# A change to a kernel

A Trainium2 kernel in raw Bass. Each change is traced through the code before it is run; then its result is given, and at the end why.

## The inputs

From the reference program:

~~~python
kernel_name = 'mk_flamingo_gated_d1_seqx_r4_1c551d'
~~~

The reference program's inputs, by name, type and shape:

~~~text
x: float32 [32, 128, 256]
ctx_768: float32 [32, 128, 192]
g_xattn: float32 [1]
g_ffn: float32 [1]
L0_xattn_Wq: float32 [256, 1024]
L0_xattn_Wk: float32 [192, 1024]
L0_xattn_Wv: float32 [192, 1024]
L0_xattn_Wo: float32 [1024, 256]
L0_xattn_bo: float32 [256]
L0_ffn_gate_w: float32 [8, 256]
L0_ffn_fc1_w: float32 [8, 1024, 256]
L0_ffn_fc1_b: float32 [8, 1, 1024]
L0_ffn_fc2_w: float32 [8, 1024, 256]
L0_ffn_fc2_b: float32 [8, 1, 256]
~~~

## The kernel

This version passes the check below. Parts that the changes do not touch are left out, as marked.

~~~python
import concourse.bass as bass
from concourse import mybir
from contextlib import ExitStack
P = 128
B, S, D, DE = 32, 128, 256, 192
HEADS, DH = 16, 64
INNER = HEADS * DH
E, H = 8, 1024
N = B * S
CAP = 2 * ((N + E - 1) // E)
EPS = 1e-5
SCALE = 1.0 / 8.0
GB = 4
NG = B // GB
TOK = GB * S
NP = HEADS // 2
DK = D // P
HALF = INNER // 2
R2 = DE - P
HK = H // P
EH = CAP // P
W = D + 2
# ... lines 23 to 26 left out
def pass_gate(eng, sem):
    eng.sem_inc(sem, 1)
# ... lines 29 to 33 left out
        self.n += 1
        return self.n
    def after(self, n=None):
        self.eng.wait_ge(self.sem, self.base + (self.n if n is None else n))
    def enter(self, base):
        self.base, self.n = base, 0
STEPS = NG * NP
MISC = {2: ["O0", "O1"], 4: ["XA", "XB"], 5: ["LG"], 6: ["PR"]}
def misc_of(u):
# ... lines 43 to 49 stand in the diff
    x_v = x.rearrange("b p d -> p b d")
    out_v = out.rearrange("b p d -> p b d")
    out_rows = out.rearrange("b p d -> (b p) d")
    with ExitStack() as keep:
        def sem(name):
            return keep.enter_context(nc.semaphore(name))
        fixed = keep.enter_context(nc.sbuf_tensor("fixed", [P, W + 2], f32))
        blank, tanh_g = fixed[:, 0:W], fixed[:, W:W + 2]
        running = keep.enter_context(nc.sbuf_tensor("running", [P, 2, GB + 1, E], f32))
        ident = keep.enter_context(nc.sbuf_tensor("ident", [P, P], f32))
        first = keep.enter_context(nc.sbuf_tensor("first", [P, E, EH], f32))
        keep.enter_context(nc.sbuf_tensor("round_up", [P, ROUND_UP], f32))
        w1_raw = keep.enter_context(nc.sbuf_tensor("w1_raw", [P, DK, H], f32))
        w2_raw = keep.enter_context(nc.sbuf_tensor("w2_raw", [P, HK, D], f32))
        w1_split = [keep.enter_context(nc.sbuf_tensor(f"w1_split{n}", [P, DK, H], mybir.dt.float32r)) for n in range(2)]
        w2_split = [keep.enter_context(nc.sbuf_tensor(f"w2_split{n}", [P, HK, D], mybir.dt.float32r)) for n in range(2)]
        s_e0_lo = sem("e0_lo")
        shared = (s_e0_lo, first, blank, running, tanh_g, ident, w1_raw, w2_raw, w1_split, w2_split)
# ... lines 68 to 72 left out
def keep_warm(nc, bank, lhsT, rhs, count):
    for _ in range(count):
        nc.tensor.matmul(bank[:, 0:rhs.shape[-1]], lhsT, rhs, start=True, stop=True)
def load_expert(sp, fc1T, fc2, e, w1_raw, w2_raw, done_sem):
    sp.dma_start(w1_raw[:, :, :], fc1T[bass.ds(e, 1), :, :].rearrange("o (k p) h -> p (o k) h", p=P)).then_inc(done_sem, 16)
    sp.dma_start(w2_raw[:, :, :], fc2[bass.ds(e, 1), :, :].rearrange("o (k p) d -> p (o k) d", p=P)).then_inc(done_sem, 16)
def attention(nc, ctx, block, sem, x_v, out_v, disp, ctxT, g_x, g_f, wq, wk, wv, wo, bo, gateT, fc1T, fc2, shared):
    f32, f32r, i32, u32 = mybir.dt.float32, mybir.dt.float32r, mybir.dt.int32, mybir.dt.uint32
    ALU, ACT, AX = mybir.AluOpType, mybir.ActivationFunctionType, mybir.AxisListType.X
    def sb(name, shape, dt=f32):
        return ctx.enter_context(nc.sbuf_tensor(name, shape, dt))
    s_e0_lo, first, blank, running, tanh_g, ident, w1_raw, w2_raw, w1_split, w2_split = shared
    (wq_h, wq_l), (wo_h, wo_l) = w1_split, w2_split
    wk_h, wk_l, wk_d = (sb(n, [P, INNER], f32r) for n in ("wk_h", "wk_l", "wk_d"))
# ... lines 87 to 95 left out
    xn2T = work[:, 1024:2048].rearrange("p (k t) -> p k t", k=DK)
    rows = sb("rows", [P, 3, GB, D])
    xn, xr, x1 = (rows[:, n] for n in range(3))
# ... lines 99 to 102 left out
    aT_h, aT_l = sb("aT_h", [P, NP, TOK], f32r), sb("aT_l", [P, NP, TOK], f32r)
    packed = sb("packed", [P, GB, W])
    xn2 = packed[:, :, 0:D]
    flat_packed = packed.rearrange("p b w -> p (b w)")
    wv_raw, wk_raw = [work[:, 0:INNER], flat_rows[:, 1]], [flat_rows[:, 2], flat_packed[:, 0:INNER]]
    tri, ones, iota = (sb(n, [P, P]) for n in ("tri", "ones", "iota"))
    bias_o = sb("bias_o", [P, D])
    gate_sb = sb("gate_sb", [P, DK, E])
    stats1, mv1, rstd1 = sb("stats1", [P, GB, 6]), sb("mv1", [P, GB, 2]), sb("rstd1", [P, GB])
    stats2, mv2, rstd2 = sb("stats2", [P, GB, 6]), sb("mv2", [P, GB, 2]), sb("rstd2", [P, GB])
    var1, var2, mhalf = sb("var1", [P, GB]), sb("var2", [P, GB]), sb("mhalf", [P, GB])
# ... lines 114 to 116 left out
    logits, top, topi = sb("logits", [P, GB, E]), sb("top", [P, GB, E]), sb("topi", [P, GB, E], u32)
    choice = sb("choice", [P, 2, GB])
    mask = sb("mask", [P, 2, GB, E])
    gdiff = sb("gdiff", [P, GB])
    place, loc, late, slot = sb("place", [P, 3, GB, E]), sb("loc", [P, 3, GB]), sb("late", [P, 2, GB]), sb("slot", [P, 2, GB])
    ranks = sb("ranks", [P, 2 * 2 * GB * E])
    slots = sb("slots", [P, 2, GB], u32)
    token = sb("token", [P, GB])
    rank = sb("rank", [P, E, EH])
    lower_half = sb("lower_half", [P, 1])
    def ps(name):
        return ctx.enter_context(nc.psum_tensor(name, [P, TOK], f32))
    key_bank, value_bank, query_bank, out_bank = ps("key_bank"), ps("value_bank"), ps("query_bank"), ps("out_bank")
    score = [ps("score0"), ps("score1")]
    probT = [ps("probT0"), ps("probT1")]
    (
        s_consts, s_wo_in, s_c_in, s_x_in, s_xr_in, s_small_in, s_w_hi,
        s_w_lo, s_tanh, s_bias_o, s_blank, s_q_ready, s_k_ready, s_v_ready, s_s_ready, s_pt_ready,
        s_av_ready, s_o_ready, s_xt_ready, s_lg_ready, s_pr_ready, s_packed, s_f_ready, s_at_hi,
        s_f_hi, s_q_done, s_k_done, s_v_done, s_pt_done0, s_pt_done1, s_at_split, s_f_split, s_negmax,
# ... lines 137 to 143 stand in the diff
        "av_ready", "o_ready", "xt_ready", "lg_ready", "pr_ready", "packed", "f_ready", "at_hi",
        "f_hi", "q_done", "k_done", "v_done", "pt_done0", "pt_done1", "at_split", "f_split", "negmax",
# ... lines 146 to 163 stand in the diff
    def _(sp):
        def load_x(g, dst, done_sem):
            sp.dma_start(rows[:, dst], x_v[:, bass.ds(g * GB, GB), :]).then_inc(done_sem, 16)
        def load_ctx(g):
            cols = bass.ds(g * TOK, TOK)
            sp.dma_start(c_raw[:, 0, :], ctxT[0:P, cols]).then_inc(s_c_in, 16)
            sp.dma_start(c_raw[0:R2, 1, :], ctxT[P:DE, cols]).then_inc(s_c_in, 16)
            sp.dma_start(c_raw[R2:P, 1, :], ctxT[P:DE, cols]).then_inc(s_c_in, 16)
        load_x(0, 0, s_x_in)
        load_ctx(0)
        def load_kv(w, dst, half, done_sem):
            cols = slice(half * HALF, (half + 1) * HALF)
# ... lines 176 to 178 left out
        for half in range(2):
            cols = slice(half * HALF, (half + 1) * HALF)
            load_kv(wv, wv_raw[half], half, s_wv_in[half])
            sp.dma_start(w1_raw[:, :, cols], wq[:, cols].rearrange("(k p) n -> p k n", p=P)).then_inc(s_wq_in[half], 16)
            load_kv(wk, wk_raw[half], half, s_wk_in[half])
        for k, (src, n) in enumerate(((g_x, 0), (g_f, 1))):
            sp.dma_start(tanh_g[:, n:n + 1], src.rearrange("(o n) -> o n", o=1).to_broadcast([P, 1])).then_inc(s_small_in, 16)
        sp.dma_start(bias_o[:, :], bo.rearrange("(o n) -> o n", o=1).to_broadcast([P, D])).then_inc(s_small_in, 16)
        sp.dma_start(gate_sb[:, :, :], gateT.rearrange("(k p) e -> p k e", p=P)).then_inc(s_small_in, 16)
        sp.dma_start(w2_raw[:, :, :], wo.rearrange("(j p) n -> p j n", p=P)).then_inc(s_wo_in, 16)
        def iteration(g, nxt, has_prev):
# ... lines 190 to 195 left out
            if has_prev:
                if not isinstance(g, int) or g > 1:
                    sp.wait_ge(s_o_done, 2 * g - 2)
                load_x(g - 1, 1, s_xr_in)
                store(g - 1, g)
        def store(g, whole):
            sp.wait_ge(s_stats2, whole)
            sp.dma_start(out_v[:, bass.ds(g * GB, GB), :], x1).then_inc(s_x1_out, 16)
# ... lines 204 to 207 left out
        sp.dma_start(disp.rearrange("(t p) w -> p t w", p=P),
                     blank[:, :].unsqueeze(1).to_broadcast([P, E * CAP // P, W])).then_inc(s_blank_out, 16)
        sp.wait_ge(s_w_lo, 2)
        sp.wait_ge(s_w_rest, 4)
        load_expert(sp, fc1T, fc2, 0, w1_raw, w2_raw, s_e0_in)
        iteration(1, 2, True)
        for g in range(2, NG - 1):
            iteration(g, g + 1, True)
# ... lines 216 to 222 stand in the diff
        sp.wait_ge(s_c_in, 48 * NG)
    @block.gpsimd
    def _(pool):
        me = Steps(pool, s_pool_self)
        me.mark(nc.gpsimd.memset(ident[:, :], 0.0))
        me.mark(nc.gpsimd.memset(tri[:, :], 1.0))
        nc.gpsimd.memset(ones[:, :], 1.0)
        nc.gpsimd.memset(lower_half[:, :], 0.0)
# ... lines 231 to 233 left out
        nc.gpsimd.affine_select(out=ident[:, :], in_=ident[:, :], compare_op=ALU.not_equal, fill=1.0, base=0,
# ... lines 235 to 240 left out
        nc.gpsimd.iota(rank[:, :, :], pattern=[[0, E], [P, EH]], base=0, channel_multiplier=1,
# ... lines 242 to 244 left out
        nc.gpsimd.memset(blank[:, D + 1:W], 0.0).then_inc(s_blank, 1)
# ... lines 246 to 248 left out
        pool.sem_inc(s_consts, 1)
        def copy(out_, in_):
            return nc.gpsimd.tensor_scalar(out_, in_, 1.0, 0.0, ALU.mult, ALU.add)
        def rstd(var_mv, var, r, ready, value, out_sem, b=slice(0, GB)):
            pool.wait_ge(ready, value)
            pass_gate(pool, s_pool_gate)
            me.mark(nc.gpsimd.tensor_scalar(var[:, b], var_mv[:, b, 1], EPS, None, ALU.add))
            me.after()
            nc.gpsimd.tensor_tensor(r[:, b], var[:, b], mhalf[:, b], ALU.pow).then_inc(out_sem, 1)
        def split_ctx(n):
# ... lines 259 to 261 left out
            if n == 0:
                pool.wait_ge(s_c0_hi, 1)
# ... lines 264 to 273 left out
        def split(pieces):
# ... lines 275 to 283 left out
            pool.sem_inc(s_w_rest, 1)
        cols, whole = slice(HALF, INNER), slice(0, P)
        pool.wait_ge(s_wv_in[1], 48)
        split([(wv_h[:, cols], wv_l[:, cols], wv_raw[1][:, 0:HALF], whole), (wv_d[:, cols], wv_e[:, cols], wv_raw[1][:, HALF:INNER], slice(R2, P))])
        pool.wait_ge(s_wq_in[1], 16)
        split([(wq_h[:, k, cols], wq_l[:, k, cols], w1_raw[:, k, cols], whole) for k in range(DK)])
        pool.wait_ge(s_wk_in[1], 48)
        split([(wk_h[:, cols], wk_l[:, cols], wk_raw[1][:, 0:HALF], whole), (wk_d[:, cols], wk_e[:, cols], wk_raw[1][:, HALF:INNER], slice(0, R2))])
        pool.wait_ge(s_wo_in, 16)
        split([(wo_h[:, j, :], wo_l[:, j, :], w2_raw[:, j, :], whole) for j in range(NP)])
        def add_bias(g):
            pool.wait_ge(s_xr_in, 16 * g)
            pool.wait_ge(s_bias_o, 1)
            for b in range(GB):
                last = nc.gpsimd.tensor_tensor(xr[:, b, :], xr[:, b, :], bias_o[:, :], ALU.add)
            last.then_inc(s_xr_ready, 1)
        def dispatch(g):
            pool.wait_ge(s_disp_done, g)
            pass_gate(pool, s_pool_gate)
            me.mark(nc.gpsimd.tensor_scalar(token[:, :], token[:, :], float(TOK), None, ALU.add))
# ... lines 304 to 309 stand in the diff
            pass_gate(pool, s_pool_gate)
            for j in range(2):
                if j == 1 and g < NG:
                    pool.wait_ge(s_disp, 16 * GB * (2 * g - 1))
                for b in range(GB):
                    pool.indirect_dma_start(
                        out=disp[:, :], out_offset=bass.IndirectOffsetOnAxis(ap=slots[:, j, b:b + 1], axis=0),
                        in_=packed[:, b, :], in_offset=None,
                        bounds_check=E * CAP - 1, oob_is_err=False).then_inc(s_disp, 16)
        def dispatched(g):
# ... lines 320 to 323 left out
            pool.sem_inc(s_disp_done, 1)
        def iteration(g, has_prev, has_next):
            if has_prev:
                add_bias(g)
            if has_next:
                rstd(mv1, var1, rstd1, s_stats1, g + 2, s_rstd1)
            if has_prev:
                rstd(mv2, var2, rstd2, s_stats2, g, s_rstd2)
            else:
                split_ctx(1)
            if g < NG - 2:
                pool.wait_ge(s_k_ready, NP * (g + 1))
                split_ctx(g + 2)
            if g == NG - 1:
                add_bias(NG)
            if has_prev:
# ... lines 340 to 347 stand in the diff
        for g in range(NG):
            iteration(g, g > 0, g < NG - 1)
        finish()
    @block.tensor
    def _(pe):
        mm = nc.tensor.matmul
        pe.wait_ge(s_consts, 1)
        def query(u):
            c = slice((u % NP) * P, (u % NP + 1) * P)
            pe.wait_ge(*query_bank_free(u))
            if u % NP == 0:
                pe.wait_ge(s_f_split, 2 * (u // NP) + 2)
            if u == 0:
                pe.wait_ge(s_w_lo, 2)
            if u == NP // 2:
                pe.wait_ge(s_w_rest, 2)
            for k in range(DK):
                mm(query_bank[:, :], wq_h[:, k, c], xT_h[:, k, :], start=(k == 0), stop=False)
                mm(query_bank[:, :], wq_h[:, k, c], xT_l[:, k, :], start=False, stop=False)
                last = mm(query_bank[:, :], wq_l[:, k, c], xT_h[:, k, :], start=False, stop=(k == DK - 1))
            last.then_inc(s_q_ready, 1)
        def keys_main(i):
            g, j = divmod(i, NP)
            c = slice(j * P, (j + 1) * P)
            if i == 0:
                pe.wait_ge(s_v_done, V_AHEAD)
# ... lines 374 to 384 left out
        def keys_rest(i):
            g, j = divmod(i, NP)
            c = slice(j * P, (j + 1) * P)
            mm(key_bank[:, :], wk_e[0:R2, c], c_d[g % 2][0:R2, :], start=False, stop=True).then_inc(s_k_ready, 1)
# ... lines 389 to 400 left out
        def values_rest(bank, i):
# ... lines 402 to 404 left out
            mm(bank[:, :], c_t[g % 2][R2:P, keys], wv_e[R2:P, cols], start=False, stop=True).then_inc(s_v_ready, 1)
        def front(bank, k):
            for b in range(GB):
                last = nc.tensor.transpose(bank[:, b * P:(b + 1) * P], xn[:, b, k * P:(k + 1) * P], ident[:, :])
            last.then_inc(s_f_ready, 1)
        def transpose_probs(w):
            for hh in range(2):
                pe.wait_ge(s_p_ready, 2 * w + hh + 1)
                pe.wait_ge((s_pt_done0, s_pt_done1)[hh], w)
                for b in range(GB):
                    last = nc.tensor.transpose(probT[hh][:, b * P:(b + 1) * P], probs[w % 2][:, hh * GB + b, :], ident[:, :])
                last.then_inc(s_pt_ready, 1)
        def weigh_values(w):
            g, j = divmod(w, NP)
            bank = attended_bank(w)
            pe.wait_ge(s_v_done, NP * g + GB * (j // GB + 1))
            pe.wait_ge(s_pt_done0, w + 1)
            pe.wait_ge(s_pt_done1, w + 1)
            for b in range(GB):
                for hh in range(2):
                    cols = slice((j % 4) * P + hh * DH, (j % 4) * P + (hh + 1) * DH)
                    last = mm(bank[hh * DH:(hh + 1) * DH, b * P:(b + 1) * P], v_sb[:, j // 4, b, cols],
                              pT[:, hh, b * P:(b + 1) * P], start=True, stop=True)
            last.then_inc(s_av_ready, 1)
        def scores(u):
            pe.wait_ge(s_q_done, u + 1)
            pe.wait_ge(s_k_done, u + 1)
            pe.wait_ge(s_exp, 2 * u)
            for b in range(GB):
                for hh in range(2):
                    r, t = slice(hh * DH, (hh + 1) * DH), slice(b * P, (b + 1) * P)
                    last = mm(score[hh][:, t], q_sb[r, t], k_sb[u % 2][r, t], start=True, stop=True)
                    if b == GB - 1:
                        last.then_inc(s_s_ready, 1)
        def project_out(bank, g, b0):
            pe.wait_ge(s_w_rest, 4)
            pe.wait_ge(s_at_split, 8 * g - 1)
            for i in range(2):
                o, t = bank[:, i * D:(i + 1) * D], slice((b0 + i) * P, (b0 + i + 1) * P)
                for j in range(NP):
                    if i == 0 and j == NP - 1:
                        pe.wait_ge(s_at_split, 8 * g)
                    mm(o, aT_h[:, j, t], wo_h[:, j, :], start=(j == 0), stop=False)
                    mm(o, aT_h[:, j, t], wo_l[:, j, :], start=False, stop=False)
                    last = mm(o, aT_l[:, j, t], wo_h[:, j, :], start=False, stop=(j == NP - 1))
            last.then_inc(s_o_ready, 1)
        def misc(kind, bank, g):
# ... lines 452 to 461 stand in the diff
                pe.wait_ge(s_xb_done, g)
                for b in range(GB):
                    for k in range(DK):
# ... lines 465 to 470 stand in the diff
                mm(bank[:, 0:64], tri[:, :], flat, start=True, stop=True)
                mm(bank[:, 64:128], ones[:, :], flat, start=True, stop=True).then_inc(s_pr_ready, 1)
            else:
                if kind == "FA":
                    pe.wait_ge(s_xn_ready, g + 2)
                front(bank, 0 if kind == "FA" else 1)
        keep_warm(nc, key_bank, ident[:, :], ident[:, :], 16)
        pe.wait_ge(s_xn_ready, 1)
        front(query_bank, 0)
        front(out_bank, 1)
        pe.wait_ge(s_w_lo, 1)
        for i, bank in ((0, value_bank), (1, key_bank)):
            values_main(bank, i)
            values_rest(bank, i)
        def step(u):
# ... lines 486 to 489 left out
            if u == 0:
                keys_main(0)
                keys_rest(0)
                pe.wait_ge(s_v_done, 1)
                values_main(value_bank, i)
                keys_main(1)
            else:
                if u + 1 < STEPS:
                    keys_main(u + 1)
                if i < STEPS:
                    pe.wait_ge(s_v_done, i)
                    values_main(value_bank, i)
            if kinds:
                pe.wait_ge(s_q_done, u + 1)
                misc(kinds[0], query_bank, u // NP)
            if kinds[1:]:
                pe.wait_ge(s_at_split, w)
                misc(kinds[1], out_bank, u // NP)
            if u + 1 < STEPS:
                keys_rest(u + 1)
            if i < STEPS:
                values_rest(value_bank, i)
            scores(u)
            if w >= 0:
                if kinds[1:]:
                    pe.wait_ge(*misc_done(kinds[1], u // NP))
                else:
                    pe.wait_ge(s_at_split, w)
                weigh_values(w)
# ... lines 519 to 548 stand in the diff
    @block.scalar
    def _(act):
        def high(out_, in_, scale=1.0):
            return nc.scalar.activation(out_, in_, ACT.Copy, scale=scale)
        act.wait_ge(s_c_in, 48)
        high(c_h[0][:, :], c_raw[:, 0, :])
        high(c_t[0][:, :], c_raw[:, 1, :]).then_inc(s_c0_hi, 1)
        act.wait_ge(s_wv_in[0], 48)
        high(wv_h[:, 0:HALF], wv_raw[0][:, 0:HALF])
        high(wv_d[:, 0:HALF], wv_raw[0][:, HALF:INNER]).then_inc(s_w_hi, 1)
        for k in range(DK):
            act.wait_ge(s_f_ready, k + 1)
            high(xT_h[:, k, :], (query_bank, out_bank)[k][:, :]).then_inc(s_f_hi, 1)
        act.wait_ge(s_wq_in[0], 16)
        high(wq_h[:, :, 0:HALF], w1_raw[:, :, 0:HALF]).then_inc(s_w_hi, 1)
        act.wait_ge(s_wk_in[0], 48)
        high(wk_h[:, 0:HALF], wk_raw[0][:, 0:HALF])
        high(wk_d[:, 0:HALF], wk_raw[0][:, HALF:INNER]).then_inc(s_w_hi, 1)
        act.wait_ge(s_small_in, 64)
        nc.scalar.activation(tanh_g[:, :], tanh_g[:, :], ACT.Tanh).then_inc(s_tanh, 1)
        def attention_high(w):
            act.wait_ge(s_av_ready, w + 1)
            high(aT_h[:, w % NP, :], attended_bank(w)[:, :]).then_inc(s_at_hi, 1)
        def exponentials(w, hh):
            act.wait_ge(s_negmax, 2 * w + 1 + hh)
            for b in range(GB):
                c = hh * GB + b
                last = nc.scalar.activation(probs[w % 2][:, c, :], score[hh][:, b * P:(b + 1) * P], ACT.Exp,
                                            bias=negmax[:, w % 2, c:c + 1], accum_out=sums[:, w % 2, c:c + 1])
            last.then_inc(s_exp, 1)
        def keys_out(i):
            act.wait_ge(s_k_ready, i + 1)
            high(k_sb[i % 2][:, :], key_bank[:, :]).then_inc(s_k_done, 1)
        def values_out(i):
            g, n = divmod(i, NP)
            act.wait_ge(s_v_ready, i + 1)
            if g > 0 and n % GB == 0:
                act.wait_ge(s_av_ready, NP * (g - 1) + GB * (n // GB + 1))
            high(v_sb[:, n // GB, n % GB, :], value_bank[:, :]).then_inc(s_v_done, 1)
        def step(u):
# ... lines 589 to 596 left out
            high(q_sb[:, :], query_bank[:, :], SCALE).then_inc(s_q_done, 1)
            if "XA" in kinds:
                act.wait_ge(s_xt_ready, 2 * g - 1)
                high(xn2T[:, 0, :], query_bank[:, :]).then_inc(s_xa_done, 1)
            if "PR" in kinds:
                act.wait_ge(s_gdiff, g)
                nc.scalar.activation(packed[:, :, D + 1], gdiff[:, :], ACT.Exp).then_inc(s_gexp, 1)
            if "FA" in kinds:
                for k in range(DK):
                    act.wait_ge(s_f_ready, 2 * g + 3 + k)
                    high(xT_h[:, k, :], (query_bank, out_bank)[k][:, :]).then_inc(s_f_hi, 1)
            if u == 0:
                keys_out(0)
            if u + 1 < STEPS:
                keys_out(u + 1)
            if u + V_AHEAD < STEPS:
                values_out(u + V_AHEAD)
        def finish():
            attention_high(STEPS - 3)
            for hh in range(2):
                exponentials(STEPS - 1, hh)
            attention_high(STEPS - 2)
            attention_high(STEPS - 1)
            act.wait_ge(s_e0_in, 32)
            high(wq_h[:, :, :], w1_raw[:, :, :]).then_inc(s_e0_hi, 1)
# ... lines 622 to 628 stand in the diff
            high(wo_h[:, :, :], w2_raw[:, :, :]).then_inc(s_e0_hi, 1)
        for u in range(STEPS):
            step(u)
        finish()
    @block.vector
    def _(dve):
        me = Steps(dve, s_dve_self)
        V = nc.vector
        def low(out_, full, high_):
            return V.tensor_tensor(out_, full, high_.bitcast(f32), ALU.subtract)
        def row_stats(src, st, batches):
            for b in batches:
                last = me.mark(V.bn_stats(st[:, b, :], src[:, b, :]))
            return last
        def stats(src, st, mv, out_sem):
            whole_stats(row_stats(src, st, range(GB)), st, mv, out_sem)
        def whole_stats(n, st, mv, out_sem, batches=range(GB)):
            me.after(n)
            pass_gate(dve, s_dve_gate)
            for b in batches:
                last = V.bn_aggr(mv[:, b, :], st[:, b, :])
            last.then_inc(out_sem, 1)
        def normalise(dst, src, mv, r, out_sem, batches=range(GB)):
            for b in batches:
                last = V.tensor_scalar(dst[:, b, :], src[:, b, :], mv[:, b, 0:1], r[:, b:b + 1], ALU.subtract, ALU.mult)
            last.then_inc(out_sem, 1)
# ... lines 655 to 658 left out
        def low_kv(raw, l, h, d, e, r):
            low(l[:, 0:HALF], raw[:, 0:HALF], h[:, 0:HALF])
            low(e[r, 0:HALF], raw[r, HALF:INNER], d[r, 0:HALF]).then_inc(s_w_lo, 1)
        def first_values(b, bank):
            dve.wait_ge(s_v_ready, b + 1)
            V.tensor_copy(v_sb[:, 0, b, :], bank[:, :]).then_inc(s_v_done, 1)
        dve.wait_ge(s_w_hi, 1)
        low_kv(wv_raw[0], wv_l, wv_h, wv_d, wv_e, slice(R2, P))
        for k in range(DK):
            dve.wait_ge(s_f_hi, k + 1)
            low(xT_l[:, k, :], (query_bank, out_bank)[k][:, :], xT_h[:, k, :]).then_inc(s_f_split, 1)
        dve.wait_ge(s_w_hi, 2)
        low(wq_l[:, :, 0:HALF], w1_raw[:, :, 0:HALF], wq_h[:, :, 0:HALF]).then_inc(s_w_lo, 1)
        first_values(0, value_bank)
        dve.wait_ge(s_w_hi, 3)
        low_kv(wk_raw[0], wk_l, wk_h, wk_d, wk_e, slice(0, R2))
        first_values(1, key_bank)
        dve.wait_ge(s_tanh, 1)
        V.tensor_scalar(bias_o[:, :], bias_o[:, :], tanh_g[:, 0:1], None, ALU.mult).then_inc(s_bias_o, 1)
        def route_masks(g):
            pass_gate(dve, s_dve_gate)
            for b in range(GB):
                n = me.mark(V.max(top[:, b, :], logits[:, b, :]))
            me.after(n)
            n = me.mark(V.tensor_tensor(gdiff[:, :], top[:, :, 1], top[:, :, 0], ALU.subtract))
            for b in range(GB):
                n = me.mark(V.max_index(topi[:, b, :], top[:, b, :], logits[:, b, :]))
# ... lines 686 to 696 stand in the diff
            dve.wait_ge(s_pr_done, g)
            pr = ranks[:, :].rearrange("p (w j b e) -> p w j b e", w=2, j=2, b=GB)
            for b in range(GB):
                n = me.mark(V.tensor_tensor(running[:, :, b + 1, :], pr[:, 1, :, b, :], running[:, :, b, :], ALU.add))
                me.after(n)
        def route_slots(g):
            pr = ranks[:, :].rearrange("p (w j b e) -> p w j b e", w=2, j=2, b=GB)
            n = me.mark(V.tensor_tensor(place[:, 0:2], pr[:, 0], running[:, :, 0:GB, :], ALU.add))
            n = me.mark(V.tensor_tensor(place[:, 2], mask[:, 1], running[:, 0, GB, :].unsqueeze(1).to_broadcast([P, GB, E]),
                                        ALU.mult))
            me.after(n)
            n = me.mark(V.tensor_tensor(place[:, 0:2], place[:, 0:2], mask[:, :, :, :], ALU.mult))
            me.after(n)
            n = me.mark(V.tensor_reduce(loc[:, :, :], place[:, :, :, :], axis=AX, op=ALU.add))
            n = me.mark(V.tensor_scalar(slot[:, 0, :], choice[:, 0, :], float(CAP), None, ALU.mult))
            n = me.mark(V.tensor_scalar(slot[:, 1, :], choice[:, 1, :], float(CAP), float(CAP - 1), ALU.mult, ALU.add))
            me.after(n)
            n = me.mark(V.tensor_tensor(loc[:, 2, :], loc[:, 2, :], loc[:, 1, :], ALU.add))
# ... lines 715 to 720 left out
            V.tensor_tensor(slots[:, :, :], slot[:, :, :], late[:, :, :], ALU.add).then_inc(s_slot_ready, 1)
        def attention_low(w):
            dve.wait_ge(s_at_hi, w + 1)
            low(aT_l[:, w % NP, :], attended_bank(w)[:, :], aT_h[:, w % NP, :]).then_inc(s_at_split, 1)
# ... lines 725 to 730 left out
        def probs_out(w):
            for hh, pt_done in enumerate((s_pt_done0, s_pt_done1)):
                dve.wait_ge(s_pt_ready, 2 * w + 1 + hh)
                V.tensor_copy(pT[:, hh, :], probT[hh][:, :]).then_inc(pt_done, 1)
        def scale_probs(w, hh):
            c = slice(hh * GB, (hh + 1) * GB)
            dve.wait_ge(s_exp, 2 * w + 1 + hh)
            n = me.mark(V.reciprocal(rsum[:, c], sums[:, w % 2, c]))
            me.after(n)
            V.tensor_tensor(probs[w % 2][:, c, :], probs[w % 2][:, c, :],
                            rsum[:, c].unsqueeze(2).to_broadcast([P, GB, P]), ALU.mult).then_inc(s_p_ready, 1)
# ... lines 742 to 745 left out
        def residual(g, bank, n):
            dve.wait_ge(s_o_ready, 2 * g - 1 + n)
            V.scalar_tensor_tensor(out=x1[:, 2 * n:2 * n + 2, :], in0=bank[:, :].rearrange("p (b d) -> p b d", b=2),
                                   scalar=tanh_g[:, 0:1], in1=xr[:, 2 * n:2 * n + 2, :], op0=ALU.mult,
                                   op1=ALU.add).then_inc(s_o_done, 1)
            dve.wait_ge(s_o_done, 2 * g - 1 + n)
            return row_stats(x1, stats2, (2 * n, 2 * n + 1))
        def step(u):
# ... lines 754 to 773 left out
            if has_next and j == NP - 1:
                for k in range(DK):
                    dve.wait_ge(s_f_hi, 2 * g + 3 + k)
                    low(xT_l[:, k, :], (query_bank, out_bank)[k][:, :], xT_h[:, k, :]).then_inc(s_f_split, 1)
            if has_prev and j == 2:
                residual_start(g)
                residual(g, query_bank, 0)
                whole_stats(residual(g, out_bank, 1), stats2, mv2, s_stats2)
            if has_prev and j == 3:
                dve.wait_ge(s_rstd2, g)
                dve.wait_ge(s_disp_done, g)
                normalise(xn2, x1, mv2, rstd2, s_xn2_ready)
            if has_prev and j == 4:
                dve.wait_ge(s_xt_ready, 2 * g)
                V.tensor_copy(xn2T[:, 1, :], out_bank[:, :]).then_inc(s_xb_done, 1)
            if has_prev and j == 5:
                dve.wait_ge(s_lg_ready, g)
                V.tensor_copy(logits[:, :, :], query_bank[:, 0:GB * E].rearrange("p (b e) -> p b e", b=GB)).then_inc(
# ... lines 792 to 797 stand in the diff
                route_counts(g)
            if has_prev and j == 7:
                route_slots(g)
        def finish():
            maxima(STEPS - 1)
            probs_out(STEPS - 2)
            attention_low(STEPS - 3)
            for hh in range(2):
                scale_probs(STEPS - 1, hh)
# ... lines 807 to 836 stand in the diff
        for u in range(STEPS):
            step(u)
        finish()
def experts(nc, ctx, block, sem, out_rows, disp, fc1T, fc1b, fc2, fc2b, shared):
    f32, f32r, i32, u32 = mybir.dt.float32, mybir.dt.float32r, mybir.dt.int32, mybir.dt.uint32
    ALU, ACT, AX = mybir.AluOpType, mybir.ActivationFunctionType, mybir.AxisListType.X
    def sb(name, shape, dt=f32):
        return ctx.enter_context(nc.sbuf_tensor(name, shape, dt))
    s_e0_lo, first, blank, running, tanh_g, ident, w1_raw, w2_raw, w1_split, w2_split = shared
    w1_h, w1_l = [w1_split[0], sb("w1_h1", [P, DK, H], f32r)], [w1_split[1], sb("w1_l1", [P, DK, H], f32r)]
    w2_h, w2_l = [w2_split[0], sb("w2_h1", [P, HK, D], f32r)], [w2_split[1], sb("w2_l1", [P, HK, D], f32r)]
    eo = [sb(f"eo_{n}", [P, GB, D]) for n in range(2)]
    rT_h, rT_l = sb("rT_h", [P, DK, TOK], f32r), sb("rT_l", [P, DK, TOK], f32r)
    hid = [sb(f"hid{n}", [P, TOK]) for n in range(2)]
# ... lines 851 to 857 stand in the diff
    gate = [sb(f"gate{n}", [P, GB]) for n in range(2)]
    den, share = sb("den", [P, GB]), sb("share", [P, GB])
    def ps(name):
        return ctx.enter_context(nc.psum_tensor(name, [P, TOK], f32))
    up = [ps("up0"), ps("up1")]
    rT = [ps("rT0"), ps("rT1")]
    down = [ps(f"down{n}") for n in range(GB)]
    (
        s_w_in, s_w_hi, s_w_lo, s_b_in0, s_b_in1, s_rows0, s_rows1,
        s_rt_ready, s_rt_hi, s_rt_split, s_up_ready, s_hid, s_hid_hi, s_hid_split, s_down_ready, s_eo_raw,
        s_eo_raw2, s_eo_ready, s_scatter0, s_scatter1, s_meta, s_dve_self, s_pool_gate,
    ) = (sem("e_" + name) for name in (
        "w_in", "w_hi", "w_lo", "b_in0", "b_in1", "rows0", "rows1",
        "rt_ready", "rt_hi", "rt_split", "up_ready", "hid", "hid_hi", "hid_split", "down_ready", "eo_raw",
        "eo_raw2", "eo_ready", "scatter0", "scatter1", "meta", "dve_self", "pool_gate",
# ... lines 873 to 880 left out
    def _(sp):
        def load_bias(e, par):
            sp.dma_start(b1[par][:, :], fc1b[bass.ds(e, 1), :, :].rearrange("o p m -> p (o m)")).then_inc(biases[par], 16)
            sp.dma_start(b2[par][:, :], fc2b[bass.ds(e, 1), 0, :].to_broadcast([P, D])).then_inc(biases[par], 16)
        def step(e, nxt, par, first=False):
            if first:
                sp.wait_ge(s_e0_lo, 2)
# ... lines 888 to 897 left out
        def load_rows(e, half):
            src = disp_v[bass.ds(e, 1), half * TOK:(half + 1) * TOK, :]
            sp.dma_start(rows[half][:, :, :], src.rearrange("o (i p) w -> p (o i) w", p=P)).then_inc(rows_in[half], 16)
        for half in range(2):
# ... lines 902 to 910 left out
        sp.wait_ge(s_w_in, 32 * E)
        sp.wait_ge(biases[0], 32 * (E // 2 + 1))
        sp.wait_ge(biases[1], 32 * (E // 2))
        for half in range(2):
            sp.wait_ge(rows_in[half], 16 * (E + 1))
            sp.wait_ge(scatters[half], 16 * GB * E)
    @block.gpsimd
    def _(pool):
        def scatter(n, e, par, half):
# ... lines 920 to 922 left out
            for i in range(GB):
# ... lines 924 to 926 left out
                pool.indirect_dma_start(
# ... lines 928 to 930 left out
                    compute_op=ALU.add).then_inc(scatters[half], 16)
# ... lines 932 to 939 left out
        for done in scatters:
            pool.wait_ge(done, 16 * GB * E)
    @block.tensor
    def _(pe):
        mm = nc.tensor.matmul
        def transpose_rows(loads, half):
            pe.wait_ge(rows_in[half], loads)
            for k in range(DK):
                for b in range(GB):
                    last = nc.tensor.transpose(rT[k][:, b * P:(b + 1) * P], rows[half][:, b, k * P:(k + 1) * P], ident[:, :])
                last.then_inc(s_rt_ready, 1)
        def group(n, e, par, half):
            for m in range(HK):
                if not (isinstance(n, int) and n == 0 and m < 2):
                    pe.wait_ge(s_hid, 8 * n + m - 1)
                if m == 0:
                    pe.wait_ge(s_rt_split, 2 * n + 2)
                    if isinstance(e, int) and e == 0:
                        pe.wait_ge(s_e0_lo, 2)
# ... lines 959 to 961 left out
                for k in range(DK):
                    mm(up[m % 2][:, :], w1_h[par][:, k, c], rT_h[:, k, :], start=(k == 0), stop=False)
                    mm(up[m % 2][:, :], w1_h[par][:, k, c], rT_l[:, k, :], start=False, stop=False)
                    last = mm(up[m % 2][:, :], w1_l[par][:, k, c], rT_h[:, k, :], start=False, stop=(k == DK - 1))
                last.then_inc(s_up_ready, 1)
            transpose_rows(16 * (e + 1) if half == 0 else 16 * (e + 2), 1 - half)
            for k, i in [(k, i) for tiles in ((0, 1), (2,), (3,)) for k in range(HK) for i in tiles]:
# ... lines 969 to 976 left out
                last = mm(o, hid_l[:, k, t], w2_h[par][:, k, :], start=False, stop=(k == HK - 1))
                if k == HK - 1:
                    last.then_inc(s_down_ready, 1)
        def wait_warm(count):
            keep_warm(nc, down[0], w1_h[0][:, 0, 0:P], w1_h[0][:, 0, 0:TOK], count)
# ... lines 982 to 989 left out
    def _(act):
        def split_high(e, par):
            act.wait_ge(s_w_in, 32 * e)
            nc.scalar.activation(w1_h[par][:, :, :], w1_raw[:, :, :], ACT.Copy).then_inc(s_w_hi, 1)
# ... lines 994 to 1022 left out
    def _(dve):
        me = Steps(dve, s_dve_self)
        V = nc.vector
        def meta(n, e, half):
# ... lines 1027 to 1039 left out
            V.scalar_tensor_tensor(out=gate[half][:, :], in0=share[:, :], scalar=tanh_g[:, 1:2], in1=den[:, :],
                                   op0=ALU.mult, op1=ALU.mult).then_inc(s_meta, 1)
# ... lines 1042 to 1051 left out
        def group(n, e, par, half):
# ... lines 1053 to 1064 left out
            for i in range(GB):
# ... lines 1066 to 1068 left out
                V.tensor_tensor(eo_raw[:, i, :], down[i][:, 0:D], b2[par][:, :], ALU.add).then_inc(s_eo_raw, 1)
            dve.wait_ge(s_eo_raw, 4 * n + 4)
            dve.sem_inc(s_eo_raw2, 1)
# ... lines 1072 to 1103 left out
~~~

## The check

Each version is built for the chip and then run in the instruction-level simulator with its race detector on. The run must end, and the outputs must be finite and agree with the reference within bounds. A version can fail by a data race, a semaphore race, a deadlock, NaN or inf, wrong values, a read of memory that it has not written, or a refusal by the build. The simulator fills memory that was never written with NaN and refuses most reads of bytes that still belong to an earlier tile. The race detector takes semaphore waits and drains, with what follows from them, as order. Queue order serves between TensorE's matmuls and transposes, except in the row-tile case below; on another engine it does not order a compute instruction's write after an earlier compute instruction's read, whatever the distance. It also counts as data races, when nothing orders them, two engines on one PSUM bank and 32-partition quadrant, reads included; two matmuls from different row tiles of one tiling mode into one bank and quadrant; and two Pool instructions in which different Q7 cores both read or both write the same 16 partitions, the cores being counted from each operand's start partition. A wait on an engine's compute instruction covers its earlier compute instructions. Most reads of SBUF or PSUM bytes last written under another tensor's name are refused, padding included.

## Change 1, to the kernel above

~~~diff
--- before.py
+++ after.py
@@ -43,7 +43,9 @@
     g, j = divmod(u, NP)
     if j == NP - 1:
         return ["FA", "FB"] if g < NG - 1 else []
-    return MISC.get(j, []) if g > 0 else []
+    if g == 0:
+        return ["GC"] if j == 5 else []
+    return MISC.get(j, [])
 def gated_block(nc, x, ctxT, g_x, g_f, wq, wk, wv, wo, bo, gateT, fc1T, fc1b, fc2, fc2b, out):
     f32 = mybir.dt.float32
     disp = nc.dram_tensor("disp", [E * CAP, W], f32, kind="Internal").ap()
@@ -137,7 +139,7 @@
         s_exp, s_p_ready, s_o_done, s_xa_done, s_xb_done, s_lg_done, s_pr_done, s_first_done, s_stats1,
         s_rstd1, s_xn_ready, s_stats2, s_rstd2, s_xn2_ready, s_mask_ready, s_gdiff, s_gexp,
         s_slot_ready, s_blank_out, s_disp, s_disp_done, s_c_ready, s_xr_ready, s_x1_out, s_w_rest,
-        s_dve_self, s_pool_self, s_dve_gate, s_pool_gate, s_e0_in, s_c0_hi, s_e0_hi,
+        s_dve_self, s_pool_self, s_dve_gate, s_pool_gate, s_e0_in, s_c0_hi, s_e0_hi, s_gc_ready, s_gc_done,
     ) = (sem("a_" + name) for name in (
         "consts", "wo_in", "c_in", "x_in", "xr_in", "small_in", "w_hi",
         "w_lo", "tanh", "bias_o", "blank", "q_ready", "k_ready", "v_ready", "s_ready", "pt_ready",
@@ -146,18 +148,20 @@
         "exp", "p_ready", "o_done", "xa_done", "xb_done", "lg_done", "pr_done", "first_done", "stats1",
         "rstd1", "xn_ready", "stats2", "rstd2", "xn2_ready", "mask_ready", "gdiff", "gexp",
         "slot_ready", "blank_out", "disp", "disp_done", "c_ready", "xr_ready", "x1_out", "w_rest",
-        "dve_self", "pool_self", "dve_gate", "pool_gate", "e0_in", "c0_hi", "e0_hi",
+        "dve_self", "pool_self", "dve_gate", "pool_gate", "e0_in", "c0_hi", "e0_hi", "gc_ready", "gc_done",
     ))
     s_wv_in, s_wq_in, s_wk_in = ([sem(f"a_{n}_in{half}") for half in range(2)] for n in ("wv", "wq", "wk"))
     def misc_done(kind, g):
         return {
             "O0": (s_o_done, 2 * g - 1), "O1": (s_o_done, 2 * g), "XA": (s_xa_done, g), "XB": (s_xb_done, g),
-            "LG": (s_lg_done, g), "PR": (s_pr_done, g),
+            "LG": (s_lg_done, g), "PR": (s_pr_done, g), "GC": (s_gc_done, 1),
             "FA": (s_f_split, 2 * g + 3), "FB": (s_f_split, 2 * g + 4),
         }[kind]
     def query_bank_free(u):
         kinds = misc_of(u - 1) if u else []
         return misc_done(kinds[0], (u - 1) // NP) if kinds else (s_q_done, u)
+    def last_bank(b):
+        return (query_bank, score[0], value_bank, score[1])[b]
     def attended_bank(w):
         return key_bank if w == STEPS - 1 else out_bank
     @block.sync
@@ -216,7 +220,7 @@
         iteration(NG - 1, None, True)
         sp.wait_ge(s_o_done, 2 * NG - 2)
         load_x(NG - 1, 1, s_xr_in)
-        store(NG - 1, NG + 1)
+        store(NG - 1, NG)
         sp.wait_ge(s_x1_out, 16 * NG)
         sp.wait_ge(s_disp_done, NG + 1)
         sp.wait_ge(s_x_in, 16 * NG)
@@ -304,6 +308,7 @@
             me.after()
             pass_gate(pool, s_pool_gate)
             copy(packed[:, :, D], token[:, :]).then_inc(s_packed, 1)
+            pool.wait_ge(s_xn2_ready, g)
             pool.wait_ge(s_gexp, g)
             pool.wait_ge(s_slot_ready, g)
             pool.wait_ge(s_packed, g)
@@ -340,8 +345,7 @@
                 dispatch(g)
             dispatched(g)
         def finish():
-            for half in range(2):
-                rstd(mv2, var2, rstd2, s_stats2, NG + half, s_rstd2, slice(2 * half, 2 * half + 2))
+            rstd(mv2, var2, rstd2, s_stats2, NG, s_rstd2)
             dispatch(NG)
             dispatched(NG)
         pool.wait_ge(s_consts, 1)
@@ -452,10 +456,10 @@
             if kind in ("O0", "O1"):
                 project_out(bank, g, 0 if kind == "O0" else 2)
             elif kind in ("XA", "XB"):
-                pe.wait_ge(s_xn2_ready, g)
+                pe.wait_ge(s_o_done, 2 * g)
                 k = 0 if kind == "XA" else 1
                 for b in range(GB):
-                    last = nc.tensor.transpose(bank[:, b * P:(b + 1) * P], xn2[:, b, k * P:(k + 1) * P], ident[:, :])
+                    last = nc.tensor.transpose(bank[:, b * P:(b + 1) * P], x1[:, b, k * P:(k + 1) * P], ident[:, :])
                 last.then_inc(s_xt_ready, 1)
             elif kind == "LG":
                 pe.wait_ge(s_xa_done, g)
@@ -465,6 +469,10 @@
                         last = mm(bank[:, b * E:(b + 1) * E], xn2T[:, k, b * P:(b + 1) * P], gate_sb[:, k, :],
                                   start=(k == 0), stop=(k == DK - 1))
                 last.then_inc(s_lg_ready, 1)
+            elif kind == "GC":
+                pe.wait_ge(s_small_in, 64)
+                mm(bank[:, 0:E], ones[:, :], gate_sb[:, 0, :], start=True, stop=False)
+                mm(bank[:, 0:E], ones[:, :], gate_sb[:, 1, :], start=False, stop=True).then_inc(s_gc_ready, 1)
             elif kind == "PR":
                 pe.wait_ge(s_mask_ready, g)
                 flat = mask[:, :, :, :].rearrange("p j b e -> p (j b e)")
@@ -519,30 +527,46 @@
         def wait_warm(count):
             keep_warm(nc, key_bank, wk_h[:, 0:P], wk_h[:, 0:TOK], count)
         def finish():
+            def project_pairs(pairs, batches):
+                for j in pairs:
+                    pe.wait_ge(s_at_split, STEPS - NP + j + 1)
+                    for b in batches:
+                        o, t = last_bank(b)[:, 0:D], slice(b * P, (b + 1) * P)
+                        mm(o, aT_h[:, j, t], wo_h[:, j, :], start=(j == 0), stop=False)
+                        mm(o, aT_h[:, j, t], wo_l[:, j, :], start=False, stop=False)
+                        last = mm(o, aT_l[:, j, t], wo_h[:, j, :], start=False, stop=(j == NP - 1))
+                        if j == NP - 1 and b % 2 == 1:
+                            last.then_inc(s_o_ready, 1)
             transpose_probs(STEPS - 2)
+            pe.wait_ge(s_v_done, STEPS)
+            project_pairs((0, 1), (0, 2))
             pe.wait_ge(s_at_split, STEPS - 2)
             weigh_values(STEPS - 2)
+            project_pairs((2, 3, 4), (0, 2))
             transpose_probs(STEPS - 1)
+            pe.wait_ge(s_exp, 16 * NG)
+            project_pairs((0, 1, 2, 3), (1, 3))
             weigh_values(STEPS - 1)
-            project_out(query_bank, NG, 0)
-            project_out(value_bank, NG, 2)
+            project_pairs((5,), (0, 2))
+            project_pairs((4, 5), (1, 3))
+            project_pairs((6, 7), range(GB))
             for half in range(2):
-                pe.wait_ge(s_xn2_ready, NG + half)
-                pe.wait_ge(s_exp, 16 * NG)
+                pe.wait_ge(s_o_done, 2 * NG - 1 + half)
+                pe.wait_ge((s_pt_done0, s_pt_done1)[half], 8 * NG)
                 for k in range(DK):
                     for b in range(2):
-                        last = nc.tensor.transpose(score[half][:, (2 * k + b) * P:(2 * k + b + 1) * P],
-                                                   xn2[:, 2 * half + b, k * P:(k + 1) * P], ident[:, :])
+                        last = nc.tensor.transpose(probT[half][:, (2 * k + b) * P:(2 * k + b + 1) * P],
+                                                   x1[:, 2 * half + b, k * P:(k + 1) * P], ident[:, :])
                 last.then_inc(s_xt_ready, 1)
+            for half in range(2):
                 pe.wait_ge(s_xa_done, NG + half)
-                pe.wait_ge((s_pt_done0, s_pt_done1)[half], 8 * NG)
                 for b in range(2):
                     for k in range(DK):
-                        last = mm(probT[half][:, b * E:(b + 1) * E], xn2T[:, k, (2 * half + b) * P:(2 * half + b + 1) * P],
+                        last = mm(out_bank[:, (2 * half + b) * E:(2 * half + b + 1) * E], xn2T[:, k, (2 * half + b) * P:(2 * half + b + 1) * P],
                                   gate_sb[:, k, :], start=(k == 0), stop=(k == DK - 1))
                 last.then_inc(s_lg_ready, 1)
-            misc("PR", out_bank, NG)
-            wait_warm(40)
+            misc("PR", key_bank, NG)
+            wait_warm(70)
         for u in range(STEPS):
             step(u)
         finish()
@@ -622,7 +646,7 @@
             for half in range(2):
                 act.wait_ge(s_xt_ready, 2 * (NG - 1) + 1 + half)
                 high(xn2T[:, :, half * 2 * P:(half + 1) * 2 * P],
-                     score[half][:, :].rearrange("p (k t) -> p k t", k=DK)).then_inc(s_xa_done, 1)
+                     probT[half][:, :].rearrange("p (k t) -> p k t", k=DK)).then_inc(s_xa_done, 1)
             act.wait_ge(s_gdiff, NG)
             nc.scalar.activation(packed[:, :, D + 1], gdiff[:, :], ACT.Exp).then_inc(s_gexp, 1)
             act.wait_ge(s_o_ready, 2 * NG)
@@ -686,11 +710,13 @@
             me.after(n)
             n = me.mark(V.tensor_copy(choice[:, :, :], topi[:, :, 0:2].rearrange("p b j -> p j b")))
             me.after(n)
-            dve.sem_inc(s_gdiff, 1)
             V.tensor_tensor(mask[:, :, :, :].rearrange("p j b e -> p (j b) e"),
                             iota[:, 0:E].unsqueeze(1).to_broadcast([P, 2 * GB, E]),
                             choice[:, :, :].rearrange("p j b -> p (j b)").unsqueeze(2).to_broadcast([P, 2 * GB, E]),
                             ALU.is_equal).then_inc(s_mask_ready, 1)
+        def gate_logits(g):
+            dve.wait_ge(s_rstd2, g)
+            V.tensor_tensor(gdiff[:, :], gdiff[:, :], rstd2[:, :], ALU.mult).then_inc(s_gdiff, 1)
         def route_counts(g):
             n = me.mark(V.tensor_copy(running[:, :, 0, :], running[:, :, GB, :]))
             me.after(n)
@@ -792,6 +818,13 @@
                     s_lg_done, 1)
                 dve.wait_ge(s_lg_done, g)
                 route_masks(g)
+                gate_logits(g)
+            if g == 0 and j == 5:
+                dve.wait_ge(s_gc_ready, 1)
+                for k in range(DK):
+                    last = V.scalar_tensor_tensor(out=gate_sb[:, k, :], in0=query_bank[:, 0:E], scalar=-1.0 / D, in1=gate_sb[:, k, :],
+                                                  op0=ALU.mult, op1=ALU.add)
+                last.then_inc(s_gc_done, 1)
             if has_prev and j == 6:
                 dve.wait_ge(s_pr_ready, g)
                 V.tensor_copy(ranks[:, :], query_bank[:, 0:4 * GB * E]).then_inc(s_pr_done, 1)
@@ -807,30 +840,31 @@
             attention_low(STEPS - 2)
             probs_out(STEPS - 1)
             attention_low(STEPS - 1)
-            dve.wait_ge(s_e0_hi, 1)
-            low(wq_l[:, :, :], w1_raw[:, :, :], wq_h[:, :, :]).then_inc(s_e0_lo, 1)
             residual_start(NG)
-            last = residual(NG, query_bank, 0)
-            whole_stats(last, stats2, mv2, s_stats2, (0, 1))
+            for half in range(2):
+                dve.wait_ge(s_o_ready, 2 * NG - 1 + half)
+                for b in (2 * half, 2 * half + 1):
+                    last = V.scalar_tensor_tensor(out=x1[:, b, :], in0=last_bank(b)[:, 0:D], scalar=tanh_g[:, 0:1], in1=xr[:, b, :],
+                                                  op0=ALU.mult, op1=ALU.add)
+                last.then_inc(s_o_done, 1)
+            dve.wait_ge(s_o_done, 2 * NG)
+            whole_stats(row_stats(x1, stats2, range(GB)), stats2, mv2, s_stats2)
+            dve.wait_ge(s_lg_ready, NG + 1)
+            V.tensor_copy(logits[:, :, :], out_bank[:, 0:GB * E].rearrange("p (b e) -> p b e", b=GB)).then_inc(s_lg_done, 1)
+            dve.wait_ge(s_lg_done, NG)
+            route_masks(NG)
             dve.wait_ge(s_rstd2, NG)
             dve.wait_ge(s_disp_done, NG)
-            normalise(xn2, x1, mv2, rstd2, s_xn2_ready, (0, 1))
-            last = residual(NG, value_bank, 1)
-            whole_stats(last, stats2, mv2, s_stats2, (2, 3))
-            dve.wait_ge(s_rstd2, NG + 1)
-            normalise(xn2, x1, mv2, rstd2, s_xn2_ready, (2, 3))
-            for half in range(2):
-                dve.wait_ge(s_lg_ready, NG + half)
-                V.tensor_copy(logits[:, 2 * half:2 * half + 2, :],
-                              probT[half][:, 0:2 * E].rearrange("p (b e) -> p b e", b=2)).then_inc(s_lg_done, 1)
-            dve.wait_ge(s_lg_done, NG + 1)
-            route_masks(NG)
+            normalise(xn2, x1, mv2, rstd2, s_xn2_ready)
             dve.wait_ge(s_pr_ready, NG)
-            V.tensor_copy(ranks[:, :], out_bank[:, 0:4 * GB * E]).then_inc(s_pr_done, 1)
+            V.tensor_copy(ranks[:, :], key_bank[:, 0:4 * GB * E]).then_inc(s_pr_done, 1)
+            gate_logits(NG)
             route_counts(NG)
             route_slots(NG)
             V.tensor_tensor(first[:, :, :], rank[:, :, :],
                             running[:, 0, GB, :].unsqueeze(2).to_broadcast([P, E, EH]), ALU.is_lt).then_inc(s_first_done, 1)
+            dve.wait_ge(s_e0_hi, 1)
+            low(wq_l[:, :, :], w1_raw[:, :, :], wq_h[:, :, :]).then_inc(s_e0_lo, 1)
             dve.wait_ge(s_e0_hi, 2)
             low(wo_l[:, :, :], w2_raw[:, :, :], wo_h[:, :, :]).then_inc(s_e0_lo, 1)
             dve.wait_ge(s_first_done, 1)
@@ -851,7 +885,9 @@
     sb("line_up_hid", [P, LINE_UP])
     hid_h, hid_l = sb("hid_h", [P, HK, TOK], f32r), sb("hid_l", [P, HK, TOK], f32r)
     eo_raw = sb("eo_raw", [P, GB, D])
-    rows = [sb(f"rows_{n}", [P, GB, W]) for n in range(2)]
+    rows = [sb("rows_0", [P, GB, W])]
+    sb("line_up_rows", [P, 96 // 4])
+    rows.append(sb("rows_1", [P, GB, W]))
     b2 = [sb(f"b2_{n}", [P, D]) for n in range(2)]
     b1 = [sb(f"b1_{n}", [P, HK]) for n in range(2)]
     index = [sb(f"index{n}", [P, GB], u32) for n in range(2)]
~~~

### Trace

1. Hunks in order.
 - `misc_of`: at g = 0, j = 5 gives `["GC"]`.
 - Semaphores `s_gc_ready` and `s_gc_done` are added. `misc_done` gets "GC". `last_bank(b)` = query_bank, score0, value_bank, score1.
 - Sync: the last store waits `s_stats2` ≥ NG.
 - Pool: `dispatch` waits `s_xn2_ready` ≥ g. `finish` has one `rstd`.
 - TensorE: XA/XB transpose `x1` after `s_o_done` ≥ 2g. The GC matmuls are new.
 - TensorE `finish`: `project_pairs` over four banks, transposes into probT, logits into out_bank, PR into key_bank, then `wait_warm(70)`.
 - ScalarE: reads probT in place of score.
 - VectorE: `gate_logits` increments `s_gdiff`. A GC block rewrites `gate_sb`. `finish` is reordered, with ranks taken from key_bank.
 - Experts: 96 bytes of padding between rows_0 and rows_1.

2. GC, u = 5. TensorE waits `s_q_done` ≥ 6, so ScalarE's copy out of query_bank is finished. `pe.wait_ge(s_small_in, 64)` covers all four small loads, `gate_sb` being the fourth. `ones` was set before `s_consts`. The two matmuls sum both 128-row halves, giving the column sum over D = 256. VectorE waits `s_gc_ready` and computes gate − sum/256 in place, with one PSUM input and one SBUF input, which is legal. Can query(6) overwrite the bank early? `query_bank_free(6)` returns `(s_gc_done, 1)`, so it cannot. That wait also orders the first "LG" read of `gate_sb` (u = 13) after the rewrite.

3. Arithmetic. Σ x1·(gate − mean gate) equals Σ (x1 − mean x1)·gate, so the new logits lack only the positive factor rstd. The top-2 order does not depend on that factor. `gate_logits` multiplies `gdiff` by `rstd2` per token before the exponential. The values agree up to rounding.

4. `gdiff` ordering. Inside `route_masks` the subtract is marked, and the later `me.after(n)` on the `choice` copy covers it. `gate_logits` then waits `s_rstd2` ≥ g and alone increments `s_gdiff`, once per group. Can Pool overwrite `rstd2` first? Its next `rstd` waits `s_stats2` at g + 1, a VectorE increment issued after `gate_logits`, so that read is covered.

5. XA/XB on `x1` in the loop. `s_o_done` ≥ 2g follows both residual halves. The next write of `x1` is the residual of g + 1, and VectorE has by then waited `s_xt_ready` ≥ 2g at j = 4. The transposes are over by that point.

6. Dispatch. Its order after `xn2` already follows from `s_slot_ready` ≥ g, which VectorE increments after `normalise`. The new `pool.wait_ge(s_xn2_ready, g)` states it directly. Increments: one per group 1..7 plus one in `finish`, 8 = NG. `s_stats2` likewise totals 8, matching the store and Pool's single `rstd`.

7. `project_pairs`. Banks 0 and 2 get pairs 0,1; 2,3,4; 5; 6,7. Banks 1 and 3 get 0–3; 4,5; 6,7. Each bank gets pairs 0 to 7 once, with start only at j = 0 and one open group per bank.
 - query_bank is free through `s_q_done` in the last `scores`, and value_bank through `s_v_done` ≥ STEPS.
 - The score banks are free through `s_exp` ≥ 128 = 2·64.
 - `s_o_ready` is incremented after b = 1 and after b = 3, which makes 16 = 2·NG, as ScalarE expects before it overwrites `wo_h`.
 - Does any `s_at_split` wait deadlock? j = 5 needs STEPS − 2, already awaited. j = 7 needs STEPS, supplied by `attention_low(STEPS - 1)`, which depends, through ScalarE, on `weigh_values(STEPS - 1)`, issued earlier. No cycle.

8. Last transposes and logits. probT is guarded by `s_pt_done` ≥ 64. `s_xt_ready` reaches 15 and 16, as ScalarE expects. out_bank was last read by `attention_low(STEPS - 2)`, and `s_at_split` ≥ STEPS covers that. `s_lg_ready` reaches NG + 1 = 9, matching VectorE's wait. Each logits group of two matmuls closes before the next start, so clearing the bank's bits does no harm.

9. PR in key_bank. Before the write, key_bank held the attention output for STEPS − 1, read by ScalarE and VectorE. `s_at_split` ≥ STEPS covers both reads. Afterwards VectorE runs:
 `dve.wait_ge(s_pr_ready, NG)`
 `V.tensor_copy(ranks[:, :], key_bank[:, 0:4 * GB * E])`, which is 128 columns.
 What does TensorE do after `s_pr_ready`? The next line is `wait_warm(70)`, which is `keep_warm(nc, key_bank, wk_h[:, 0:P], wk_h[:, 0:TOK], count)`. It issues 70 matmuls, each writing `bank[:, 0:512]` of the same key_bank.

10. Is there a wait between them? `misc("PR", key_bank, NG)` ends with the matmul that increments `s_pr_ready`. `wait_warm` and `keep_warm` contain no wait, and `s_pr_done` is awaited by VectorE only. So the first warm matmul may start directly after the PR matmuls, while VectorE's copy is released by the same point. Nothing orders the two. They share one bank and all four quadrants, and the columns overlap. The Trainium skill's PSUM page says a TensorE write beside a VectorE read on one bank and quadrant raises `PSUM_COLLISION`, and that the hardware does not arbitrate. Before the change PR lay in out_bank and the warm matmuls in key_bank, so the two were apart. The counts would also be overwritten with products of `wk_h`.

11. Remaining places. In `finish`, `normalise` writes `packed` after `s_disp_done` ≥ NG. ScalarE's gate column follows `gate_logits`, which is issued later still. The expert padding is 24 floats. The total space cannot be formed from the printed lines.

12. Weighing. No build or deadlock fault shows in the printed lines. The unordered pair of step 10 exists on every schedule: TensorE warm writes to key_bank against VectorE's read of the ranks. The wrong counts would only follow from it. The forecast is that the race detector reports key_bank between the warm matmuls and the copy into `ranks`.

Verdict before the run: it fails with a data race (chance of passing: 4 in 100).

### Result

The version failed with a data race.

~~~text
PsumBankConflict: PSUM bank conflict (core 0): DVE READ(key_bank) and the earlier PE WRITE(key_bank) both use PSUM bank 0, partitions 0-31, and nothing orders them: the earlier instruction is PE instruction #3572 and engine DVE is only synchronized with PE instructions through #3554.
Prior Instruction I-5403 :  PE Matmult out=[dt.float32@key_bank_set:[[512, 128], [1, 512]]] in=[dt.float32r@wk_h_set:[[1024, 128], [1, 512]], dt.float32r@wk_h_set:[[1024, 128], [1, 128]]] start_tensor_calc=True stop_tensor_calc=True tile_size=(128, 128) tile_position=(0, 0) 
Current Instruction I-8609 : DVE TensorCopy wait:S[a_pr_ready]>=8 out=[dt.float32@ranks_set:[[128, 128], [1, 128]]] in=[dt.float32@key_bank_set:[[512, 128], [1, 128]]]  update:S[a_pr_done]++1
~~~

## Trying a fix

Step 10 found this pair: PE #3572 is a warm matmul into `key_bank`, and the DVE copy into `ranks` knows PE only through #3554. The repair must separate them. Warming `query_bank` does so without delaying TensorE; its last reader precedes the awaited `s_o_done` ≥ 2·NG.

~~~diff
--- before.py
+++ after.py
@@ -567,5 +567,5 @@
                 last.then_inc(s_lg_ready, 1)
             misc("PR", key_bank, NG)
-            wait_warm(70)
+            keep_warm(nc, query_bank, wk_h[:, 0:P], wk_h[:, 0:TOK], 70)
         for u in range(STEPS):
             step(u)
~~~

The ranks stay alone in `key_bank`, and no printed instruction reads `query_bank` after the residual that TensorE has awaited. No semaphore count or allocation changes, and the build already accepted the space. The remaining risk is a fault in the experts or in lines left out that the bank conflict hid, such as an order the old `finish` supplied. A pass is likely. Chance of passing: 82 in 100.

The patched version passed the check.

The run confirms that no race remains between the warm matmuls and the read of the ranks; the patched version was not run on a chip. The patch cures the fault: it adds no wait and gives up no part of the change, and the ranks stay in `key_bank`. In the printed lines `wait_warm` now has no caller, yet its body still names `key_bank`. It could be mended or removed.

## Why change 1 failed

The deciding rule is exclusion between engines on one PSUM bank and quadrant, from the PSUM page of the Trainium skill and from the check. Before the change two different banks protected these lines, not a wait: PR went to `out_bank`.

A chip would be harmed (not run): the page has such an overlap raise an error with wrong data, and the warm products would also replace the counts.

The trace in hindsight. The forecast was right. Steps 9 and 10 decided it: both uses of `key_bank`, 128 columns read against 512 written, no wait between. Step 10 makes a false statement: "`s_pr_done` is awaited by VectorE only". TensorE awaits it too, in the loop: after a PR step `query_bank_free` returns `misc_done("PR", ...)`, so `query` waits for `(s_pr_done, g)`. In `finish` TensorE has no such wait, so the finding holds. The recounts of `s_o_ready` 16, `s_xt_ready` 16, `s_lg_ready` 9 and `s_xn2_ready` 8 agree. The patched version keeps the other edits, so the check accepts the centred gate, the scaled `gdiff` and the transposes of `x1` together, though no run tested them one by one. Step 11 formed no space sum, since that needs left-out lines.

To carry over. When a result is moved to another PSUM bank, list every other use of the same bank and quadrants, before and after, warm-up matmuls with unused output included. For each that conflicts with the result's writer or reader, find the order, by waits or drains and what follows from them, that keeps the two apart; between two TensorE instructions queue order serves, except for different row tiles of one tiling mode.
